# A change to a kernel

A Trainium2 kernel in raw Bass. Each change is traced through the code before it is run; then its result is given, and at the end why.

## The inputs

From the reference program:

~~~python
kernel_name = 'mk_sandwich_d1_jaxref_r2_701821'
_drawn_inputs = setup_inputs
def setup_inputs(seed: int=0):
    np.random.seed(seed)
    _w = jnp.asarray
    def _L0_attn_setup():
        import jax, jax.numpy as jnp
        import numpy as np
        B, S, H, NH = (8, 2048, 512, 16)
        HD = H // NH
        EPS_ATTN = 1e-06
        EPS_LN = 1e-12
        key = jax.random.key(seed)
        ks = jax.random.split(key, 10)
        s = 1.0 / np.sqrt(H)
        return {'input_tensor': jax.random.normal(ks[0], (B, S, H), dtype=jnp.float32), 'attention_mask': jnp.zeros((B, S), dtype=jnp.int32), 'Wq': jax.random.normal(ks[1], (H, H), dtype=jnp.float32) * s, 'bq': jnp.zeros((H,), dtype=jnp.float32), 'Wk': jax.random.normal(ks[2], (H, H), dtype=jnp.float32) * s, 'bk': jnp.zeros((H,), dtype=jnp.float32), 'Wv': jax.random.normal(ks[3], (H, H), dtype=jnp.float32) * s, 'bv': jnp.zeros((H,), dtype=jnp.float32), 'Wd': jax.random.normal(ks[4], (H, H), dtype=jnp.float32) * s, 'bd': jnp.zeros((H,), dtype=jnp.float32), 'gamma': jnp.ones((H,), dtype=jnp.float32), 'beta': jnp.zeros((H,), dtype=jnp.float32)}
    _L0_attn_in = _L0_attn_setup()
    def _L0_ffn_setup():
        import jax, jax.numpy as jnp
        import numpy as np
        B, N, D = (4, 1024, 512)
        SPARSITY = 0.01
        key = jax.random.key(seed)
        k1, k2, k3 = jax.random.split(key, 3)
        x = jax.random.normal(k1, (B, N, D), dtype=jnp.float32)
        spatial = jax.random.normal(k2, (D, D), dtype=jnp.float32) * 0.02
        freq = jnp.fft.fft(spatial, axis=-1)
        k = int(D * SPARSITY)
        mag = jnp.abs(freq)
        kth = jax.lax.top_k(mag, k)[0][:, -1:]
        w_sparse = jnp.where(mag >= kth, freq, 0.0 + 0j)
        bias = jax.random.normal(k3, (D,), dtype=jnp.float32) * 0.01
        return {'x': x, 'w_freq_real': jnp.real(w_sparse).astype(jnp.float32), 'w_freq_imag': jnp.imag(w_sparse).astype(jnp.float32), 'bias': bias}
    _L0_ffn_in = _L0_ffn_setup()
    _d = {'L0_attn_input_tensor': _L0_attn_in['input_tensor'], 'L0_attn_attention_mask': _L0_attn_in['attention_mask'], 'L0_attn_Wq': _L0_attn_in['Wq'], 'L0_attn_bq': _L0_attn_in['bq'], 'L0_attn_Wk': _L0_attn_in['Wk'], 'L0_attn_bk': _L0_attn_in['bk'], 'L0_attn_Wv': _L0_attn_in['Wv'], 'L0_attn_bv': _L0_attn_in['bv'], 'L0_attn_Wd': _L0_attn_in['Wd'], 'L0_attn_bd': _L0_attn_in['bd'], 'L0_attn_gamma': _L0_attn_in['gamma'], 'L0_attn_beta': _L0_attn_in['beta'], 'L0_ffn_w_freq_real': _L0_ffn_in['w_freq_real'], 'L0_ffn_w_freq_imag': _L0_ffn_in['w_freq_imag'], 'L0_ffn_bias': _L0_ffn_in['bias']}
    _x0 = _d['L0_attn_input_tensor']
    _d['L0_attn_input_tensor'] = jax.random.normal(jax.random.fold_in(jax.random.key(seed), 1), (8, 2048, 512), dtype=_x0.dtype)
    del _x0
    return _d
def setup_inputs(seed=0):
    import zlib
    import numpy as np
    out = dict(_drawn_inputs(seed))
    spreads = {'L0_attn_bq': (0.0, 2.0),
     'L0_attn_bk': (0.0, 2.0),
     'L0_attn_bv': (0.0, 0.1),
     'L0_attn_bd': (0.0, 0.1),
     'L0_attn_gamma': (1.0, 0.2),
     'L0_attn_beta': (0.0, 0.1)}
    factors = {'L0_attn_Wq': 8.0, 'L0_attn_Wk': 8.0, 'L0_attn_Wv': 4.908, 'L0_ffn_bias': 21.837}
    for name, (base, spread) in spreads.items():
        noise = np.random.default_rng([zlib.crc32(name.encode()), seed]).standard_normal(out[name].shape)
        drawn = base * np.exp(spread * noise) if base else spread * noise
        out[name] = jnp.asarray(drawn.astype(out[name].dtype))
    for name, factor in factors.items():
        out[name] = (out[name] * factor).astype(out[name].dtype)
    return out
~~~

## The kernel

This version passes the check below. Parts that the changes do not touch are left out, as marked.

~~~python
from contextlib import ExitStack
import concourse.bass as bass
from concourse import mybir
P = 128
TPG = 4
F32 = mybir.dt.float32
F32R = mybir.dt.float32r
I32 = mybir.dt.int32
U32 = mybir.dt.uint32
ALU = mybir.AluOpType
ACT = mybir.ActivationFunctionType
EPS_LN = 1e-5
EPS_INNER = 1e-12
EPS_ATTN = 1e-6
RSQRT_MAGIC = 1597463007
NEWTON = 3
def ticks(i, c):
    return c * 4 + (i - 3)
def two_back(i, c):
    return c * 4 - 4 if i < 2 else c * 4 + (i - 5)
def steps(b, i, c):
    return c * 4 + (i - 3) + b * 3
def back(i, c, n):
    return (i - n, c) if i >= n else (i - n + TPG, c - 1)
def wait(eng, sem, count):
    if isinstance(count, int) and count <= 0:
        return
    eng.wait_ge(sem, count + 1)
def wait_apart(eng, sem, value, settled, least):
    eng.wait_ge(settled, least)
    eng.wait_ge(sem, value + 1)
def build(nc, x, wq, wk, wv, wd, bq, bk, bv, bd, gamma, beta, wr, wi, fbias, dft, consts, spread_f, out):
    ROWS, D = x.shape
    C = D // P
    B = 8
    NG = ROWS // (B * P * TPG)
    NH = 16
    GR = TPG * P
    assert C == 4 and NG == 4 and D == 512 and GR == 512
    with ExitStack() as ctx:
        def sb(name, shape, dt=F32):
            return ctx.enter_context(nc.sbuf_tensor(name, shape, dt))
        def sem(name):
            return ctx.enter_context(nc.semaphore(name))
        def sems(name):
            return [sem(f"{name}{i}") for i in range(TPG)]
# ... lines 47 to 107 left out
        banks = [ctx.enter_context(nc.psum_tensor(f"bank{i}", [P, D], F32)) for i in range(8)]
# ... lines 109 to 114 left out
        def setup_sems(names):
            return [sem(n) for n in names.split()]
        def made_by(names):
            return [sem(n) for n in names.split()]
# ... lines 119 to 138 left out
        def start(eng, made):
            for one in made:
                eng.sem_inc(one, 1)
        chunked = lambda a: a.rearrange("(c p) n -> p c n", p=P)
        block = ctx.enter_context(nc.Block())
        @block.sync
        def _(sp):
            start(sp, by_sp)
            def load_xa(i, c, first_row):
                wait(sp, x1f_ok[i], c - 1)
                sp.dma_start(xa[:, i, :], x[bass.ds(first_row + i * P, P), :]).then_inc(xa_in[i], 16)
            def load_xb(i, c, first_row):
                wait(sp, x2_ok[i], c - 1)
                sp.dma_start(xb[:, i, :], x[bass.ds(first_row + i * P, P), :]).then_inc(xb_in[i], 16)
            def store(i, c, first_row):
                wait(sp, fin_ok, ticks(i, c))
                sp.dma_start(out[bass.ds(first_row + i * P, P), :], x2[:, i, :]).then_inc(out_st[i], 16)
# ... lines 156 to 173 left out
            def batch(b, last):
# ... lines 175 to 177 left out
                for g in range(NG):
                    wrapped = last and g == NG - 1
                    for i in range(TPG):
                        load_xa(i, b * NG + (g + 2), 0 if wrapped else row + (g + 1) * GR)
                for k in range(NG * TPG + TPG):
                    g, i = divmod(k, TPG)
# ... lines 184 to 193 left out
        def _(pool):
# ... lines 195 to 198 left out
            def x1lo(i, c):
                wait(pool, x1hi_ok, ticks(i, c))
                pool.tensor_tensor(x1_lo[i], x1f[:, i, :], x1_hi[i], ALU.subtract).then_inc(x1lo_ok[i], 1)
            def kacc(i, c, b):
                wait(pool, k_ok, ticks(i, c))
                wait(pool, kacc_zero, b + 1)
                if i:
                    wait(pool, kacc_ok, ticks(i - 1, c))
                else:
                    wait(pool, kacc_ok, c * 4 - 4)
                pool.tensor_tensor(k_acc[:], k_acc[:], k_f[:, i % 2, :], ALU.add).then_inc(kacc_ok, 1)
            def affine(i, c):
                wait(pool, n_ok, ticks(i, c))
                pool.tensor_tensor(h[:, i % 2, :], h[:, i % 2, :], gamma_bc[:], ALU.mult).then_inc(gam_ok, 1)
                wait(pool, gam_ok, ticks(i, c))
                pool.tensor_tensor(h[:, i % 2, :], h[:, i % 2, :], beta_bc[:], ALU.add).then_inc(gb_ok, 1)
            def q_low(i, c, g):
                wait(pool, qhi_ok, ticks(i, c))
                s = slice(i * P, (i + 1) * P)
                pool.tensor_tensor(act_T[:, 1, :, s], q_T[:, :, bass.ds(g * GR + i * P, P)], act_T[:, 0, :, s],
                                   ALU.subtract).then_inc(qlo_ok, 1)
# ... lines 220 to 246 left out
        def _(act):
            start(act, by_act)
            def copy(dst, src):
                return act.activation(dst, src, ACT.Copy)
            def make_x1f(i, c):
                wait(act, ln1_ok, c)
                wait(act, x1t_ps[i], c - 1)
                wait(act, x1lo_ok[i], c - 1)
                act.activation(x1f[:, i, :], xa[:, i, :], ACT.Identity, bias=nm1[:, i:i + 1], scale=r1[:, i:i + 1]).then_inc(x1f_ok[i], 1)
            def xt_hi(i, c):
                wait(act, x1t_ps[i], c)
                wait(act, k_ps[i], c - 1)
                copy(act_T[:, 0, :, i * P:(i + 1) * P], t_ps[i % 2][:].rearrange("p (c n) -> p c n", c=C)).then_inc(xthi, 1)
            def exp_q(u, c):
                wait(act, q_ps, ticks(u, c))
                wait(act, q_ok, two_back(u, c))
                act.activation(e_q[:, u % 2, :], mm_ps[u % 2][:], ACT.Relu, bias=nbq_col[:, u:u + 1], scale=-1.0).then_inc(rq_ok, 1)
                wait(act, rq_ok, ticks(u, c))
                act.activation(e_q[:, u % 2, :], e_q[:, u % 2, :], ACT.Exp, scale=-1.0).then_inc(eq_ok, 1)
            def split_x1(i, c, b):
                wait(act, kx_done, c * 4 - 4)
                wait(act, y_ps, b * (NG * TPG))
                wait(act, x1f_ok[i], c)
                copy(x1_hi[i], x1f[:, i, :]).then_inc(x1hi_ok, 1)
            def exp_k(i, c):
                wait(act, k1_ok, ticks(i, c))
                wait(act, k_ok, two_back(i, c))
                act.activation(e_k[:, i % 2, :], k1[:, i % 2, :], ACT.Relu, bias=eps_col[:, 2:3], scale=-1.0).then_inc(rk_ok, 1)
                wait(act, rk_ok, ticks(i, c))
                act.activation(e_k[:, i % 2, :], e_k[:, i % 2, :], ACT.Exp, scale=-1.0).then_inc(ek_ok, 1)
            def split_k(i, c):
                wait(act, k_ok, ticks(i, c))
                wait(act, kx_done, two_back(i, c))
                copy(k_hi[:, i % 2, :], k_f[:, i % 2, :]).then_inc(khi_ok, 1)
            def copy_den(c):
                wait(act, d_ps, c)
                wait(act, dt_ps, c - 1)
                copy(den_sb, den_ps[0:NH, :]).then_inc(den_ok, 1)
            def z_hi(c):
                wait(act, zt_ps, c)
                wait(act, zb_done, c * 4 - 4)
                copy(z_hl[:, 0, :], den_ps[0:NH, :]).then_inc(zhi_ok, 1)
            def q_hi(i, c, g, before):
                wait(act, qp_ok, c * 4)
                wait(act, hs_done, before)
                copy(act_T[:, 0, :, i * P:(i + 1) * P], q_T[:, :, bass.ds(g * GR + i * P, P)]).then_inc(qhi_ok, 1)
            def root(j, i, c):
                wait(act, mv_ok[j], ticks(i, c))
                eps = 0 if j else 1
                act.activation(sd[:, j:j + 1], mv[:, j, 1:2], ACT.Sqrt, bias=eps_col[:, eps:eps + 1]).then_inc(sd_ok[j], 1)
            def normalise(j, dst, src, done):
                act.activation(dst, src, ACT.Identity, bias=nm[:, j:j + 1], scale=rs[:, j:j + 1]).then_inc(done, 1)
            def make_n(i):
                normalise(0, h[:, i % 2, :], h[:, i % 2, :], n_ok)
            def make_u(i):
                normalise(1, h[:, i % 2, :], h[:, i % 2, :], u_ok)
            def make_x3(i, c):
                wait(act, x3t_ps, two_back(i, c))
                normalise(2, x3[:, i % 2, :], x2[:, i, :], x3_ok)
            def x3_hi(i, c):
                wait(act, x3t_ps, ticks(i, c))
                wait(act, y_ps, two_back(i, c))
                copy(x3_T[:, i % 2, 0, :, :], t_ps[i % 2][:].rearrange("p (c n) -> p c n", c=C)).then_inc(x3hi, 1)
            def y_root(i, c):
                wait(act, y_ps, ticks(i, c))
                act.activation(junk, mm_ps[i % 2][:], ACT.Square, accum_out=ssq[:, i % 2:i % 2 + 1]).then_inc(ysq_ok, 1)
                wait(act, ysq_ok, ticks(i, c))
                act.activation(sd_y[:, i % 2:i % 2 + 1], ssq[:, i % 2:i % 2 + 1], ACT.Sqrt, bias=eps_col[:, 0:1], scale=1.0 / D).then_inc(sdy_ok, 1)
            act.wait_ge(pre, 3)
            for n, w in enumerate((w_qT, w_kT)):
                act.wait_ge(w_in3, 16 * (n + 1))
                copy(w[:, 0], x1f[:]).then_inc(split_hi, 1)
            for n in range(C):
                act.wait_ge(m1_ps, 2 * n + 1)
                copy(p_T[:, n, :], banks[0 + 2 * (n % 2)][:]).then_inc(m1_act, 1)
            for n in range(C):
                act.wait_ge(m2_c, n + 1)
                copy(w_m[:, 0, n, :], work[:, 4 + n, :]).then_inc(m2_hi, 1)
            act.wait_ge(setup_done, 1)
            for i in range(TPG):
                make_x1f(i, 1)
            for i in range(TPG):
                xt_hi(i, 1)
            def phase1(c, b, more):
                exp_q(0, c)
                exp_q(1, c)
                split_x1(0, c, b)
                split_x1(1, c, b)
                exp_q(2, c)
                split_x1(2, c, b)
                split_x1(3, c, b)
                exp_q(3, c)
                make_x1f(0, c + 1)
                make_x1f(1, c + 1)
                for i in range(TPG):
                    exp_k(i, c)
                    if i < 2:
                        make_x1f(i + 2, c + 1)
                    if more:
                        xt_hi(i, c + 1)
                    split_k(i, c)
            def slot(i, c, b, prev, coming=None, den=None, z=None):
                one, two, three, four = (back(i, c, n) if prev or i >= n else None for n in (1, 2, 3, 4))
                if coming is not None:
                    q_hi(*coming)
                if den is not None:
                    copy_den(den)
                if two:
                    root(2, *two)
                if three:
                    x3_hi(*three)
                root(0, i, c)
                if one:
                    root(1, *one)
                wait(act, nm_ok, steps(b, i, c))
                make_n(i)
                if z is not None:
                    z_hi(z)
                if four:
                    y_root(*four)
                if one:
                    make_u(one[0])
                if two:
                    make_x3(*two)
            def phase2(c, b, g, prev, more):
                done = c * 4 - 4
                slot(0, c, b, prev, (1, c, g, done), c + 1 if more else None)
                slot(1, c, b, prev, (2, c, g, done), None, c + 1 if more else None)
                slot(2, c, b, prev, (3, c, g, done))
                slot(3, c, b, prev, (0, c + 1, g + 1, c * 4 - 3) if more else None)
            def phase2_end(c, b):
                root(2, 2, c)
                x3_hi(1, c)
                wait(act, nm_ok, steps(b, 0, c + 1))
                make_x3(2, c)
                y_root(0, c)
                x3_hi(2, c)
                y_root(1, c)
                root(1, 3, c)
                wait(act, nm_ok, steps(b, 1, c + 1))
                make_u(3)
                xt_hi(0, c + 1)
                xt_hi(1, c + 1)
                root(2, 3, c)
                wait(act, nm_ok, steps(b, 2, c + 1))
                make_x3(3, c)
                y_root(2, c)
                x3_hi(3, c)
                xt_hi(2, c + 1)
                xt_hi(3, c + 1)
                y_root(3, c)
            with act.Fori(0, B) as b:
                with act.Fori(0, NG - 1) as g:
                    phase1(act.snap(b * NG + g + 1), b, True)
                c3 = act.snap(b * NG + NG)
                phase1(c3, b, False)
                wait(act, kx_done, c3 * 4)
                for j in (0, 2):
                    copy(kx_T[:, j, :], kx_ps[j][:]).then_inc(kx_act, 1)
                c0 = act.snap(b * NG + 1)
                copy_den(c0)
                z_hi(c0)
                for u in range(C):
                    wait(act, kvw_ps, b * C + (u + 1))
                    copy(kvw[:, 0, u, :], banks[u][:]).then_inc(kvwhi, 1)
                q_hi(0, c0, 0, c0 * 4 - 4)
                phase2(c0, b, 0, False, True)
                with act.Fori(1, NG - 1) as g:
                    phase2(act.snap(b * NG + g + 1), b, g, True, True)
                c3 = act.snap(b * NG + NG)
                phase2(c3, b, NG - 1, True, False)
                phase2_end(c3, b)
        @block.vector
        def _(dve):
            start(dve, by_dve)
            dve.wait_ge(w_in2, 16 * 8)
            dve.tensor_scalar(bk1_bc[:], bk1_bc[:], 1.0, None, ALU.add)
            dve.tensor_scalar(bq1_col[:], bq_col[:], 1.0, None, ALU.add)
            dve.tensor_scalar(nbq_col[:], bq_col[:], -1.0, None, ALU.mult)
            dve.wait_ge(w_in, 16 * 6)
            dve.tensor_tensor(cols[:, 0:1], ident[:, 0:1], ident[:, 1:2], ALU.add)
            dve.tensor_tensor(cols[:, 1:2], ident[:, 2:3], ident[:, 3:4], ALU.add).then_inc(cols_ok, 1)
            dve.wait_ge(cols_ok, 1)
            for n in range(2):
                dve.tensor_scalar(pick[:, n, :], ones, cols[:, n:n + 1], None, ALU.mult)
            dve.tensor_copy(spread[:], den_sb.rearrange("h (u n) -> h u n", u=C))
            for n, w in enumerate((w_qT, w_kT)):
                dve.wait_ge(split_hi, n + 1)
                dve.tensor_tensor(w[:, 1], x1f[:], w[:, 0], ALU.subtract).then_inc(split_done, 1)
            for n in range(C):
                dve.wait_ge(m1_ps, 2 * n + 2)
                dve.tensor_copy(r_T[:, n, :], banks[1 + 2 * (n % 2)][:]).then_inc(m1_dve, 1)
            setup_steps = [0]
            def link(ins):
                setup_steps[0] += 1
                ins.then_inc(m2_out, 1)
                dve.wait_ge(m2_out, setup_steps[0])
            def centre(dst, src, scale):
                link(dve.bn_stats(bn[:, 0, :], src))
                link(dve.bn_aggr(mv[:, 0, :], bn[:, 0, :]))
                return dve.tensor_scalar(dst, src, mv[:, 0, 0:1], scale, ALU.subtract, ALU.mult)
            for n in range(C):
                dve.wait_ge(m2_ps, n + 1)
                centre(work[:, 4 + n, :], banks[4 + n % 2][:], 1.0 / D).then_inc(m2_c, 1)
                dve.wait_ge(m2_hi, n + 1)
                link(dve.tensor_tensor(w_m[:, 1, n, :], work[:, 4 + n, :], w_m[:, 0, n, :], ALU.subtract))
            fb, bd_b, acc, hi_f = x1f[:, 0, :], x1f[:, 1, :], x1f[:, 2, :], x1f[:, 3, :]
            dve.wait_ge(w_in3, 16 * 4)
            link(centre(fb, fb, 1.0))
            link(dve.memset(acc, 0.0))
            for n, bias in enumerate((fb, bd_b)):
                link(dve.tensor_copy(bias_rows[:], bias))
                link(dve.tensor_copy(hi_f, bias_rows[:]))
                link(dve.tensor_tensor(bias, bias, hi_f, ALU.subtract))
                for part, row in ((hi_f, 2 * n), (bias, 2 * n + 1)):
                    link(dve.scalar_tensor_tensor(out=acc, in0=part, scalar=ident[:, row:row + 1], in1=acc, op0=ALU.mult, op1=ALU.add))
            dve.tensor_copy(bias_rows[:], acc).then_inc(setup_done, 1)
            def ln1_stats(i, c):
                dve.wait_ge(xa_in[i], c * 16)
                dve.bn_stats(stats[:, i, :], xa[:, i, :]).then_inc(ln1_bn, 1)
            LN1_STEPS = 2 + 3 * NEWTON + 2
            def ln1_finish(c, g=None):
                n = [0]
                def step(ins):
                    n[0] += 1
                    ins.then_inc(dve_ln1, 1)
                    dve.wait_ge(dve_ln1, (c - 1) * LN1_STEPS + n[0])
                dve.wait_ge(ln1_bn, c * 4)
                if g is not None:
                    dve.tensor_copy(r1_all[:, bass.ds(g * TPG, TPG)], r1[:])
                for i in range(TPG):
                    ins = dve.bn_aggr(mv1[:, i, :], stats[:, i, :])
                step(ins)
                v, y, a = nr[:, 0, :], nr[:, 1, :], nr[:, 2, :]
                step(dve.tensor_scalar(v, mv1[:, :, 1], EPS_LN, None, ALU.add))
                step(dve.tensor_scalar(a.bitcast(U32), v.bitcast(U32), 1, None, ALU.logical_shift_right))
                wait(dve, x1f_ok[3], c - 1)
                step(dve.tensor_scalar(y.bitcast(I32), a.bitcast(I32), -1, RSQRT_MAGIC, ALU.mult, ALU.add))
                for s in range(NEWTON):
                    step(dve.scalar_tensor_tensor(out=a, in0=y, scalar=-0.5, in1=v, op0=ALU.mult, op1=ALU.mult))
                    step(dve.tensor_tensor(a, a, y, ALU.mult))
                    last = s == NEWTON - 1
                    step(dve.scalar_tensor_tensor(out=r1[:] if last else y, in0=a, scalar=1.5, in1=y, op0=ALU.add, op1=ALU.mult))
                assert n[0] == LN1_STEPS
                dve.scalar_tensor_tensor(out=nm1[:], in0=mv1[:, :, 0], scalar=-1.0, in1=r1[:], op0=ALU.mult,
                                         op1=ALU.mult).then_inc(ln1_ok, 1)
            def xt_lo(i, c):
                wait(dve, xthi, ticks(i, c))
                s = slice(i * P, (i + 1) * P)
                dve.tensor_tensor(act_T[:, 1, :, s], t_ps[i % 2][:].rearrange("p (c n) -> p c n", c=C),
                                  act_T[:, 0, :, s], ALU.subtract).then_inc(xtlo, 1)
            def q_feature(u, c, g):
                wait(dve, eq_ok, ticks(u, c))
                dve.scalar_tensor_tensor(out=q_T[:, u, bass.ds(g * GR, GR)], in0=mm_ps[u % 2][:], scalar=bq1_col[:, u:u + 1],
                                         in1=e_q[:, u % 2, :], op0=ALU.add, op1=ALU.max).then_inc(q_ok, 1)
            def k_bias(i, c):
                wait(dve, k_ps[i], c)
                wait(dve, ek_ok, two_back(i, c))
                dve.tensor_tensor(k1[:, i % 2, :], mm_ps[i % 2][:], bk1_bc[:], ALU.add).then_inc(k1_ok, 1)
            def k_feature(i, c):
                wait(dve, ek_ok, ticks(i, c))
                wait(dve, kacc_ok, two_back(i, c))
                wait(dve, khi_ok, two_back(i, c))
                dve.tensor_tensor(k_f[:, i % 2, :], e_k[:, i % 2, :], k1[:, i % 2, :], ALU.max).then_inc(k_ok, 1)
            def k_low(i, c):
                wait(dve, khi_ok, ticks(i, c))
                dve.tensor_tensor(k_lo[:, i % 2, :], k_f[:, i % 2, :], k_hi[:, i % 2, :], ALU.subtract).then_inc(klo_ok, 1)
            def phase1(c, g, more):
                for i in range(TPG):
                    ln1_stats(i, c + 1)
                q_feature(0, c, g)
                ln1_finish(c + 1, g)
                for u in range(1, C):
                    q_feature(u, c, g)
                k_bias(0, c)
                for i in range(TPG):
                    k_feature(i, c)
                    if more:
                        xt_lo(i, c + 1)
                    if i + 1 < TPG:
                        k_bias(i + 1, c)
                    k_low(i, c)
            def invert(c):
                wait(dve, dt_ps, c)
                wait(dve, zt_ps, c - 1)
                dve.reciprocal(z_row[:, :, 0:NH], zrow_ps[:, 0:TPG * NH].rearrange("p (t h) -> p t h", h=NH)).then_inc(z_ok, 1)
            def z_low(c):
                wait(dve, zhi_ok, c)
                dve.tensor_tensor(z_hl[:, 1, :], den_ps[0:NH, :], z_hl[:, 0, :], ALU.subtract).then_inc(zlo_ok, 1)
            def q_scaled(u, c, g):
                wait(dve, zb_done, ticks(u, c))
                rows = bass.ds(g * GR, GR)
                dve.tensor_tensor(q_T[:, u, rows], zb_ps[u % 2][:], q_T[:, u, rows], ALU.mult).then_inc(qp_ok, 1)
            def residual(i, c):
                wait(dve, hs_done, ticks(i, c))
                dve.wait_ge(xb_in[i], c * 16)
                wait(dve, r1g_ok, c)
                dve.scalar_tensor_tensor(out=h[:, i % 2, :], in0=xb[:, i, :], scalar=r1_g[:, i:i + 1], in1=hs_ps[i % 2][:],
                                         op0=ALU.mult, op1=ALU.add).then_inc(h_ok, 1)
            def stats_of(j, src):
                dve.bn_stats(bn[:, j, :], src).then_inc(bn_ok[j], 1)
            def moments(j, i, c):
                wait_apart(dve, bn_ok[j], ticks(i, c), pre, 3)
                dve.bn_aggr(mv[:, j, :], bn[:, j, :]).then_inc(mv_ok[j], 1)
            def scales(first, end, root_of, tile, step):
                wait(dve, sd_ok[root_of], tile)
                dve.reciprocal(rs[:, first:end], sd[:, first:end]).then_inc(rs_ok, 1)
                wait(dve, rs_ok, step)
                dve.scalar_tensor_tensor(out=nm[:, first:end], in0=mv[:, first:end, 0], scalar=-1.0, in1=rs[:, first:end],
                                         op0=ALU.mult, op1=ALU.mult).then_inc(nm_ok, 1)
            def add_x(i, c):
                wait(dve, u_ok, ticks(i, c))
                wait(dve, out_st[i], c * 16 - 16)
                dve.tensor_tensor(x2[:, i, :], xb[:, i, :], h[:, i % 2, :], ALU.add).then_inc(x2_ok[i], 1)
            def x3_low(i, c):
                wait(dve, x3hi, ticks(i, c))
                dve.tensor_tensor(x3_T[:, i % 2, 1, :, :], t_ps[i % 2][:].rearrange("p (c n) -> p c n", c=C),
                                  x3_T[:, i % 2, 0, :, :], ALU.subtract).then_inc(x3lo, 1)
            def finish(i, c):
                wait(dve, sdy_ok, ticks(i, c))
                dve.reciprocal(rs_y[:, i % 2:i % 2 + 1], sd_y[:, i % 2:i % 2 + 1]).then_inc(rsy_ok, 1)
                wait(dve, rsy_ok, ticks(i, c))
                dve.scalar_tensor_tensor(out=x2[:, i, :], in0=mm_ps[i % 2][:], scalar=rs_y[:, i % 2:i % 2 + 1],
                                         in1=x2[:, i, :], op0=ALU.mult, op1=ALU.add).then_inc(fin_ok, 1)
            def stats_u(i, c):
                wait(dve, gb_ok, ticks(i, c))
                stats_of(1, h[:, i % 2, :])
            def stats_x2(i, c):
                wait(dve, x2_ok[i], c)
                stats_of(2, x2[:, i, :])
            def slot(i, c, b, prev, z=None):
                one, two, three, four = (back(i, c, n) if prev or i >= n else None for n in (1, 2, 3, 4))
                if two:
                    wait(dve, x2_ok[two[0]], two[1])
                residual(i, c)
                if two:
                    stats_of(2, x2[:, two[0], :])
                wait(dve, h_ok, ticks(i, c))
                stats_of(0, h[:, i % 2, :])
                if two:
                    moments(2, *two)
                if one:
                    stats_u(*one)
                moments(0, i, c)
                if three:
                    x3_low(*three)
                if one:
                    moments(1, *one)
                    scales(0, 3 if two else 2, 1, ticks(*one), steps(b, i, c))
                else:
                    scales(0, 1, 0, ticks(i, c), steps(b, i, c))
                if z is not None:
                    z_low(z)
                if four:
                    finish(*four)
                if one:
                    add_x(*one)
            def phase2(c, b, g, prev, more):
                dve.tensor_copy(r1_g[:], r1_all[:, bass.ds(g * TPG, TPG)]).then_inc(r1g_ok, 1)
                slot(0, c, b, prev)
                if more:
                    invert(c + 1)
                slot(1, c, b, prev, c + 1 if more else None)
                if more:
                    q_scaled(0, c + 1, g + 1)
                    q_scaled(1, c + 1, g + 1)
                slot(2, c, b, prev)
                if more:
                    q_scaled(2, c + 1, g + 1)
                    q_scaled(3, c + 1, g + 1)
                slot(3, c, b, prev)
            def phase2_end(c, b):
                stats_x2(2, c)
                moments(2, 2, c)
                x3_low(1, c)
                scales(2, 3, 2, ticks(2, c), steps(b, 0, c + 1))
                finish(0, c)
                x3_low(2, c)
                finish(1, c)
                stats_u(3, c)
                moments(1, 3, c)
                scales(1, 2, 1, ticks(3, c), steps(b, 1, c + 1))
                xt_lo(0, c + 1)
                add_x(3, c)
                stats_x2(3, c)
                moments(2, 3, c)
                xt_lo(1, c + 1)
                scales(2, 3, 2, ticks(3, c), steps(b, 2, c + 1))
                finish(2, c)
                x3_low(3, c)
                xt_lo(2, c + 1)
                xt_lo(3, c + 1)
                finish(3, c)
            for i in range(TPG):
                ln1_stats(i, 1)
            ln1_finish(1)
            for i in range(TPG):
                xt_lo(i, 1)
            with dve.Fori(0, B) as b:
                with dve.Fori(0, NG - 1) as g:
                    phase1(dve.snap(b * NG + g + 1), g, True)
                c3 = dve.snap(b * NG + NG)
                phase1(c3, NG - 1, False)
                wait(dve, kx_done, c3 * 4)
                for j in (1, 3):
                    dve.tensor_copy(kx_T[:, j, :], kx_ps[j][:]).then_inc(kx_dve, 1)
                mask4 = head_mask.unsqueeze(1).broadcast_to([P, C, P])
                wait(dve, ksum_ps, b + 1)
                dve.scalar_tensor_tensor(out=ksum_h[:], in0=t_ps[1][:, 0:C * NH].rearrange("p (u h) -> p u h", h=NH), scalar=EPS_ATTN,
                                         in1=own_head, op0=ALU.add, op1=ALU.mult).then_inc(ksum_ok, 1)
                c0 = dve.snap(b * NG + 1)
                invert(c0)
                z_low(c0)
                for u in range(C):
                    q_scaled(u, c0, 0)
                wait(dve, kv_ps, b + 1)
                dve.tensor_tensor(kv_T[:], t_ps[0][:].rearrange("p (c n) -> p c n", c=C), mask4, ALU.mult).then_inc(kv_ok, 1)
                for u in range(C):
                    wait(dve, kvwhi, b * C + (u + 1))
                    dve.tensor_tensor(kvw[:, 1, u, :], banks[u][:], kvw[:, 0, u, :], ALU.subtract).then_inc(kvwlo, 1)
                phase2(c0, b, 0, False, True)
                with dve.Fori(1, NG - 1) as g:
                    phase2(dve.snap(b * NG + g + 1), b, g, True, True)
                c3 = dve.snap(b * NG + NG)
                phase2(c3, b, NG - 1, True, False)
                phase2_end(c3, b)
        @block.tensor
        def _(pe):
            start(pe, by_pe)
            def split_product(dst, left_hi, left_lo, right_hi, right_lo, start, stop, **kw):
                pe.matmul(dst, left_hi, right_hi, start=start, stop=False, **kw)
                pe.matmul(dst, left_hi, right_lo, start=False, stop=False, **kw)
                return pe.matmul(dst, left_lo, right_hi, start=False, stop=stop, **kw)
            pe.wait_ge(w_in, 16 * 6)
            for n in range(C):
                o = slice(n * P, (n + 1) * P)
                if n >= 2:
                    pe.wait_ge(m1_act, n - 1)
                    pe.wait_ge(m1_dve, n - 1)
                for bank, right_r, right_i in ((banks[2 * (n % 2)], cosm, sinm), (banks[2 * (n % 2) + 1], sinm, ncos)):
                    for j in range(C):
                        pe.matmul(bank[:], wr_sb[:, j, o], right_r[:, j, :], start=(j == 0), stop=False)
                        mm = pe.matmul(bank[:], wi_sb[:, j, o], right_i[:, j, :], start=False, stop=(j == C - 1))
                    mm.then_inc(m1_ps, 1)
            pe.wait_ge(m1_act, C)
            pe.wait_ge(m1_dve, C)
            for n in range(C):
                o = slice(n * P, (n + 1) * P)
                if n >= 2:
                    pe.wait_ge(m2_c, n - 1)
                for j in range(C):
                    pe.matmul(banks[4 + n % 2][:], p_T[:, j, o], cosm[:, j, :], start=(j == 0), stop=False)
                    mm = pe.matmul(banks[4 + n % 2][:], r_T[:, j, o], sinm[:, j, :], start=False, stop=(j == C - 1))
                mm.then_inc(m2_ps, 1)
            def transpose_x1(i, c):
                wait(pe, x1f_ok[i], c)
                wait(pe, xtlo, two_back(i, c))
                for j in range(C):
                    mm = pe.transpose(t_ps[i % 2][:, j * P:(j + 1) * P], x1f[:, i, j * P:(j + 1) * P], ident)
                mm.then_inc(x1t_ps[i], 1)
            def project_q(u, c, b):
                wait(pe, xtlo, c * 4)
                if u < 2:
                    wait(pe, k1_ok, c * 4 - 4)
                    wait(pe, fin_ok, b * (NG * TPG))
                else:
                    wait(pe, q_ok, ticks(u - 2, c))
                for j in range(C):
                    o = slice(u * P, (u + 1) * P)
                    mm = split_product(mm_ps[u % 2][:], w_qT[:, 0, j, o], w_qT[:, 1, j, o], act_T[:, 0, j, :], act_T[:, 1, j, :],
                                       j == 0, j == C - 1)
                mm.then_inc(q_ps, 1)
            def project_k(i, c):
                if i < 2:
                    wait(pe, q_ok, ticks(i + 2, c))
                else:
                    wait(pe, k1_ok, ticks(i - 2, c))
                for j in range(C):
                    s = slice(i * P, (i + 1) * P)
                    mm = split_product(mm_ps[i % 2][:], act_T[:, 0, j, s], act_T[:, 1, j, s], w_kT[:, 0, j, :], w_kT[:, 1, j, :],
                                       j == 0, j == C - 1)
                mm.then_inc(k_ps[i], 1)
            def outer_kx(i, c, first):
                wait(pe, x1lo_ok[i], c)
                wait(pe, klo_ok, ticks(i, c))
                for j in range(C):
                    o = slice(j * P, (j + 1) * P)
                    mm = split_product(kx_ps[j][:], x1_hi[i][:, o], x1_lo[i][:, o], k_hi[:, i % 2, :], k_lo[:, i % 2, :],
                                       first, False, skip_group_check=True)
                mm.then_inc(kx_done, 1)
            def phase1(c, b, first, more):
                project_q(0, c, b)
                if not first:
                    outer_kx(2, c - 1, False)
                project_q(1, c, b)
                if not first:
                    outer_kx(3, c - 1, False)
                project_q(2, c, b)
                project_q(3, c, b)
                project_k(0, c)
                if more:
                    transpose_x1(0, c + 1)
                project_k(1, c)
                if more:
                    transpose_x1(1, c + 1)
                project_k(2, c)
                if more:
                    transpose_x1(2, c + 1)
                outer_kx(0, c, first)
                project_k(3, c)
                if more:
                    transpose_x1(3, c + 1)
                outer_kx(1, c, False)
            def denominators(c, g):
                wait(pe, qp_ok, c * 4 - 4)
                for u in range(C):
                    mm = pe.matmul(den_ps[0:NH, :], ksum_h[:, u, :], q_T[:, u, bass.ds(g * GR, GR)], start=(u == 0), stop=(u == C - 1))
                mm.then_inc(d_ps, 1)
            def turn_denominators(c):
                wait(pe, den_ok, c)
                pe.matmul(zrow_ps[:, 0:NH], ident, ones[:, 0:NH], start=True, stop=True)
                for t in range(TPG):
                    mm = pe.transpose(zrow_ps[:, t * NH:(t + 1) * NH], den_sb[:, t * P:(t + 1) * P], ident[0:NH, 0:NH])
                mm.then_inc(dt_ps, 1)
            def turn_back(c):
                wait(pe, z_ok, c)
                for t in range(TPG):
                    mm = pe.transpose(den_ps[:, t * P:(t + 1) * P], z_row[:, t, :], ident)
                mm.then_inc(zt_ps, 1)
            def spread_z(u, c):
                wait(pe, zlo_ok, c)
                if u >= 2:
                    wait(pe, qp_ok, ticks(u - 2, c))
                pe.matmul(zb_ps[u % 2][:], spread[:, u, :], z_hl[:, 0, :], start=True, stop=False)
                pe.matmul(zb_ps[u % 2][:], spread[:, u, :], z_hl[:, 1, :], start=False, stop=True).then_inc(zb_done, 1)
            def attention(i, c):
                wait(pe, qlo_ok, ticks(i, c))
                wait(pe, h_ok, two_back(i, c))
                pe.matmul(hs_ps[i % 2][:], pick[:, 1, :], bias_rows[:], start=True, stop=False)
                for u in range(C):
                    s = slice(i * P, (i + 1) * P)
                    mm = split_product(hs_ps[i % 2][:], act_T[:, 0, u, s], act_T[:, 1, u, s], kvw[:, 0, u, :], kvw[:, 1, u, :],
                                       False, u == C - 1)
                mm.then_inc(hs_done, 1)
            def transpose_x3(i, c):
                wait(pe, x3_ok, ticks(i, c))
                wait(pe, x3lo, two_back(i, c))
                for j in range(C):
                    mm = pe.transpose(t_ps[i % 2][:, j * P:(j + 1) * P], x3[:, i % 2, j * P:(j + 1) * P], ident)
                mm.then_inc(x3t_ps, 1)
            def ffn(i, c):
                wait(pe, x3lo, ticks(i, c))
                wait(pe, fin_ok, two_back(i, c))
                pe.matmul(mm_ps[i % 2][:], pick[:, 0, :], bias_rows[:], start=True, stop=False)
                for j in range(C):
                    mm = split_product(mm_ps[i % 2][:], x3_T[:, i % 2, 0, j, :], x3_T[:, i % 2, 1, j, :], w_m[:, 0, j, :], w_m[:, 1, j, :],
                                       False, j == C - 1)
                mm.then_inc(y_ps, 1)
            def phase2(c, g, prev, more):
                if more:
                    denominators(c + 1, g + 1)
                for i in range(TPG):
                    attention(i, c)
                    if more and i == 0:
                        turn_denominators(c + 1)
                    if more and i == 1:
                        turn_back(c + 1)
                    if more and i == 2:
                        spread_z(2, c + 1)
                        spread_z(3, c + 1)
                    if prev or i == 3:
                        transpose_x3(*back(i, c, 3))
                    if prev:
                        ffn(i, c - 1)
                    if more and i == 1:
                        spread_z(0, c + 1)
                        spread_z(1, c + 1)
            def phase2_end(c):
                transpose_x3(1, c)
                ffn(0, c)
                transpose_x3(2, c)
                ffn(1, c)
                wait(pe, x3lo, c * 4 - 1)
                transpose_x1(0, c + 1)
                ffn(2, c)
                transpose_x1(1, c + 1)
                wait(pe, xtlo, c * 4 + 2)
                transpose_x3(3, c)
                transpose_x1(2, c + 1)
                wait(pe, x3lo, c * 4)
                transpose_x1(3, c + 1)
                ffn(3, c)
            pe.wait_ge(setup_done, 1)
            for i in range(TPG):
                transpose_x1(i, 1)
            with pe.Fori(0, B) as b:
                wait(pe, h_ok, b * (NG * TPG))
                wait(pe, qp_ok, b * (NG * TPG))
                phase1(pe.snap(b * NG + 1), b, True, True)
                with pe.Fori(1, NG - 1) as g:
                    phase1(pe.snap(b * NG + g + 1), b, False, True)
                c3 = pe.snap(b * NG + NG)
                phase1(c3, b, False, False)
                outer_kx(2, c3, False)
                outer_kx(3, c3, False)
                wait(pe, kacc_ok, c3 * 4)
                wait(pe, xtlo, c3 * 4)
                for u in range(C):
                    mm = pe.matmul(t_ps[1][:, u * NH:(u + 1) * NH], k_acc[:, u * P:(u + 1) * P], ones[:, 0:NH], start=True, stop=True)
                mm.then_inc(ksum_ps, 1)
                wait(pe, kx_act, b * 2 + 2)
                wait(pe, kx_dve, b * 2 + 2)
                wait(pe, ksum_ok, b + 1)
                c0 = pe.snap(b * NG + 1)
                denominators(c0, 0)
                turn_denominators(c0)
                for u in range(C):
                    if u == 1:
                        turn_back(c0)
                    if u == 3:
                        spread_z(0, c0)
                        spread_z(1, c0)
                    o = slice(u * P, (u + 1) * P)
                    for j in range(C):
                        pe.matmul(t_ps[0][:, o], w_vT[:, j, o], kx_T[:, j, o], start=(j == 0), stop=False)
                    mm = pe.matmul(t_ps[0][:, o], bv_bc[:, o], k_acc[:, o], start=False, stop=True)
                mm.then_inc(kv_ps, 1)
                spread_z(2, c0)
                spread_z(3, c0)
                wait(pe, kv_ok, b + 1)
                wait(pe, qp_ok, c0 * 4)
                for u in range(C):
                    pe.matmul(banks[u][:], kv_T[:, u, :], w_dT[:, u, :], start=True, stop=True).then_inc(kvw_ps, 1)
                wait(pe, kvwlo, b * C + C)
                phase2(c0, 0, False, True)
                with pe.Fori(1, NG - 1) as g:
                    phase2(pe.snap(b * NG + g + 1), g, True, True)
                c3 = pe.snap(b * NG + NG)
                phase2(c3, NG - 1, True, False)
                phase2_end(c3)
def constants():
    import numpy as np
    d = 512
    jk = np.outer(np.arange(d), np.arange(d)) % d
    cos, sin = np.cos(2 * np.pi * jk / d), np.sin(2 * np.pi * jk / d)
    dft = np.stack([cos, sin, -cos]).astype(np.float32)
    own = (np.arange(d) // 32)[:, None] == np.arange(16)[None, :]
    head = np.arange(P) // 32
    consts = np.concatenate([np.eye(P), head[:, None] == head[None, :], np.ones((P, P)),
                             own.reshape(4, P, 16).transpose(1, 0, 2).reshape(P, 64)], axis=1).astype(np.float32)
    return dft, np.ascontiguousarray(consts), np.ascontiguousarray(own.T.astype(np.float32))
def kernel(**inputs):
    import numpy as np
    import concourse.bacc as bacc
    from concourse.bass_utils import run_bass_kernel_spmd
    a = {k[3:]: np.asarray(v) for k, v in inputs.items()}
    x = np.ascontiguousarray(a["attn_input_tensor"]).reshape(-1, 512)
    dft, consts, spread_f = constants()
# ... lines 905 to 913 left out
    aps = {n: nc.dram_tensor(f"{n}_dram", v.shape, F32, kind="ExternalInput").ap() for n, v in arrays.items()}
    out = nc.dram_tensor("out_dram", x.shape, F32, kind="ExternalOutput").ap()
# ... lines 916 to 919 left out
~~~

## The check

Each version is built for the chip and then run in the instruction-level simulator with its race detector on. The run must end, and the outputs must be finite and agree with the reference within bounds. A version can fail by a data race, a semaphore race, a deadlock, NaN or inf, wrong values, a read of memory that it has not written, or a refusal by the build. The simulator fills memory that was never written with NaN and refuses most reads of bytes that still belong to an earlier tile.

## Change 1, to the kernel above

~~~diff
--- before.py
+++ after.py
@@ -373,7 +373,9 @@
                 slot(0, c, b, prev, (1, c, g, done), c + 1 if more else None)
                 slot(1, c, b, prev, (2, c, g, done), None, c + 1 if more else None)
                 slot(2, c, b, prev, (3, c, g, done))
-                slot(3, c, b, prev, (0, c + 1, g + 1, c * 4 - 3) if more else None)
+                slot(3, c, b, prev)
+                if more:
+                    q_hi(0, c + 1, g + 1, c * 4 - 3)
             def phase2_end(c, b):
                 root(2, 2, c)
                 x3_hi(1, c)
@@ -574,58 +576,55 @@
             def stats_x2(i, c):
                 wait(dve, x2_ok[i], c)
                 stats_of(2, x2[:, i, :])
-            def slot(i, c, b, prev, z=None):
+            def slot(i, c, b, prev, z=None, scaled=()):
                 one, two, three, four = (back(i, c, n) if prev or i >= n else None for n in (1, 2, 3, 4))
                 if two:
+                    add_x(*two)
                     wait(dve, x2_ok[two[0]], two[1])
                 residual(i, c)
                 if two:
                     stats_of(2, x2[:, two[0], :])
                 wait(dve, h_ok, ticks(i, c))
                 stats_of(0, h[:, i % 2, :])
+                if one:
+                    stats_u(*one)
                 if two:
                     moments(2, *two)
+                moments(0, i, c)
                 if one:
-                    stats_u(*one)
-                moments(0, i, c)
+                    moments(1, *one)
                 if three:
                     x3_low(*three)
                 if one:
-                    moments(1, *one)
                     scales(0, 3 if two else 2, 1, ticks(*one), steps(b, i, c))
                 else:
                     scales(0, 1, 0, ticks(i, c), steps(b, i, c))
                 if z is not None:
                     z_low(z)
+                for q in scaled:
+                    q_scaled(*q)
                 if four:
                     finish(*four)
-                if one:
-                    add_x(*one)
             def phase2(c, b, g, prev, more):
                 dve.tensor_copy(r1_g[:], r1_all[:, bass.ds(g * TPG, TPG)]).then_inc(r1g_ok, 1)
                 slot(0, c, b, prev)
                 if more:
                     invert(c + 1)
                 slot(1, c, b, prev, c + 1 if more else None)
-                if more:
-                    q_scaled(0, c + 1, g + 1)
-                    q_scaled(1, c + 1, g + 1)
-                slot(2, c, b, prev)
-                if more:
-                    q_scaled(2, c + 1, g + 1)
-                    q_scaled(3, c + 1, g + 1)
-                slot(3, c, b, prev)
+                slot(2, c, b, prev, None, [(u, c + 1, g + 1) for u in (0, 1)] if more else ())
+                slot(3, c, b, prev, None, [(u, c + 1, g + 1) for u in (2, 3)] if more else ())
             def phase2_end(c, b):
+                add_x(2, c)
                 stats_x2(2, c)
                 moments(2, 2, c)
                 x3_low(1, c)
                 scales(2, 3, 2, ticks(2, c), steps(b, 0, c + 1))
                 finish(0, c)
                 x3_low(2, c)
-                finish(1, c)
                 stats_u(3, c)
                 moments(1, 3, c)
                 scales(1, 2, 1, ticks(3, c), steps(b, 1, c + 1))
+                finish(1, c)
                 xt_lo(0, c + 1)
                 add_x(3, c)
                 stats_x2(3, c)
~~~

### Trace

1. The diff in order.
   - ACT `phase2`: `q_hi(0, c + 1, ...)` moves from the head of slot 3 to after it. It touches `act_T`, `q_T`, `qp_ok`, `hs_done`, `qhi_ok`.
   - DVE `slot`, head: `add_x(*two)` is new here and `add_x(*one)` leaves the tail. It touches `h`, `xb`, `x2`, `u_ok`, `out_st`, `x2_ok`.
   - DVE `slot`, middle: `stats_u` goes before `moments(2)`, and `x3_low` goes after both `moments(0)` and `moments(1)`. It touches `bn`, `mv`, `gb_ok`, `x3_T`, `x3hi`, `x3lo`.
   - DVE `slot`, tail: `scaled` runs `q_scaled` after `scales` and before `finish`. It touches `zb_ps`, `q_T`, `zb_done`, `qp_ok`.
   - DVE `phase2`: the pairs (0,1) and (2,3) of `q_scaled` move from before slots 2 and 3 to inside them.
   - DVE `phase2_end`: `add_x(2, c)` comes first, and `finish(1, c)` drops below `scales(1, 2, ...)`.

2. ACT `q_hi(0, c+1)` waits for `qp_ok` at `(c+1)*4`, so all four `q_scaled` of c+1. Those with u=2,3 now sit in DVE slot 3 after `scales`, which waits for `sd_ok[1]` from `root(1, 2, c)` in ACT slot 3. Does ACT reach that root first? With the copy after slot 3, yes. The rest of ACT slot 3 (`nm_ok`, `y_root(3, c-1)`) needs DVE's `scales` and PE's `ffn(3, c-1)`, neither of which needs `qhi_ok` of c+1. The order of `q_low` against `affine` in the Pool body is left out. `act_T` slice 0 is still guarded by `hs_done` at `c*4-3`. This move agrees with the DVE move.

3. `add_x(*two)`: does `h` survive that long? In slot 2, `two` is (0,c) and its half is `h[:, 0]`. The next writer of that half is `residual(2, c)`, which sits behind `wait(dve, x2_ok[two[0]], two[1])`, directly after `add_x`. The read has therefore completed. The value comes from `make_u(0)` in ACT slot 1, counted by `u_ok` at `ticks(0, c)`. `make_n` for tile 2 is held behind `nm_ok` of slot 2, later still.

   For `x2`: `finish(j, c-1)` runs in slot j and `add_x(j, c)` in slot j+2. It waits for `out_st[j]` at `c*16-16`, the store of the previous value. ACT's `make_x3` in slot i waits for `nm_ok` at `steps(b, i, c)`, whose producer follows the x2 statistics. `load_xb` waits for `x2_ok[i]`, so `xb` stays until it is read. The SP interleaving is in the omitted part of `batch`; it is not guessed at.

4. Statistics order: `stats_u(one)` waits for `gb_ok` of tile i-1, fed by `make_n(i-1)` in ACT slot i-1 after `nm_ok` of slot i-1, which DVE has already issued. It writes `bn[:, 1]` only, and the last read of it was `moments(1)` a slot earlier, whose result passed through `mv_ok[1]`, ACT, `sd_ok[1]` and back to `scales`. `moments(2)` writes `mv[:, 2]`, a different row. The Trainium skill's VectorE page warns that its flush does not make a same-engine read after write safe; `moments` keeps its wait on `bn_ok[j]`, so that case is met.

5. `q_scaled(0, c+1)` and the PE stream. PE `phase2` is not touched by the diff. Its body for i == 2 runs:
   - `attention(2, c)`
   - `spread_z(2, c + 1)`, then `spread_z(3, c + 1)`
   - `transpose_x3(*back(i, c, 3))` if `prev`
   - `ffn(2, c-1)` if `prev`

   `spread_z(2, c+1)` has `wait(pe, qp_ok, ticks(u - 2, c))`, here `ticks(0, c+1)` = 4(c+1)-3 = 4c+1. With the initial increment of `start`, the wait is for 4c+2. DVE has given 4c through group c, so `q_scaled(0, c+1)` must run first. That used to precede DVE slot 2. What stands before it in DVE slot 2 now?

6. First trip: b=0, c=1, `prev` False, `more` True. In DVE slot 2, `three` is None, since i=2 is below 3. The slot does `add_x(0,1)`, `residual(2,1)`, the statistics and `scales`, then `q_scaled(0,2)` and `q_scaled(1,2)`. `residual(2,1)` needs `attention(2,1)`, issued by PE before `spread_z`. PE then waits for `qp_ok` at 6 and gets it. `spread_z(0)` and `spread_z(1)` came at the end of PE's i=1, after `z_low(2)` in DVE slot 1, so `zb_done` is met. In slot 3, `three` is (0,1); PE's `transpose_x3(0,1)` at i=3 follows `attention(3,1)` and needs only `x3_ok` from ACT slot 2. The trip completes.

7. Second trip: `Fori(1, NG - 1)`, g=1, c=2, `prev` and `more` True. In DVE slot 2, `three` is `back(2, 2, 3)` = (3,1).
   - DVE reaches `x3_low(3, 1)`, which does `wait(dve, x3hi, ticks(3, 1))`, the fourth `x3hi`.
   - `x3_hi(3, 1)` in ACT slot 2 does `wait(act, x3t_ps, ticks(3, 1))`, the fourth transpose.
   - That transpose is PE's `transpose_x3(*back(2, 2, 3))` = (3,1), in i=2, placed after `spread_z(2, 3)`.
   - `spread_z(2, 3)` waits for `qp_ok` at `ticks(0, 3)` = 9, so 10 with the offset.
   - Groups 1 and 2 gave 8 plus the initial 1, so the semaphore holds 9. The tenth comes from `q_scaled(0, 3)`, in DVE slot 2 after `x3_low(3, 1)`.

   Could another line supply either count? The printed `transpose_x3(3, ...)` outside `phase2` is in `phase2_end`, not reached yet. `qp_ok` is incremented only in `q_scaled`, by DVE. Nothing else breaks the ring.

8. Is the ring independent of `x3_low`'s place alone? `scales` in DVE slot 2 waits for `sd_ok[1]`; ACT's `root(1, 1, 2)` comes after `x3_hi(3, 1)` in ACT program order. ACT is therefore blocked before that root as well, which gives a second path through the same PE wait. PE issues its stream in order, so the transpose cannot pass the semaphore wait of the earlier matmul.

9. Remaining places. `q_scaled(2)` and `q_scaled(3)` in slot 3 wait for `spread_z(2)` and `spread_z(3)`, already behind PE's i=2; nothing in PE's i=3 waits for them. `finish(1, c)` in `phase2_end` now follows `scales(1, 2, ...)`. That `scales` waits for ACT's `root(1, 3, c)`, issued after `y_root(1, c)`, and PE's `ffn(1, c)` needs no `finish(1, c)`, so no new ring appears. No allocation or operand changes.

10. Weighing: the moves of `add_x`, the statistics and `q_hi` close. The move of `q_scaled(0)` behind `x3_low` forms a ring of DVE, ACT and PE at b=0, c=2, slot 2, on every schedule. The printed lines show no race met before it in the first group. The forecast is that the run stops there with all three engines waiting.

Verdict before the run: it deadlocks (chance of passing: 3 in 100).

### Result

The version deadlocked.

~~~text
DeadlockException: Deadlock detected!
simulate(): machine quiescent with 13 timeline(s) still parked — deadlock:
  Core 0: ACT waits for PE, PE waits for DVE, DVE waits for ACT.
  The program has branches, so an instruction said to be still to come may never run.
  Core 0: ACT is stuck at I-1180 (EventSemaphore, just before kernel.py:250): x3t_ps (Sem203) is 4 and must be >= 5. PE I-3523 (Matmult, kernel.py:794) adds 1 on each pass of its loop, and PE is stuck in that loop at I-3696; 11 more instructions would add to it.
  Core 0: PE is stuck at I-3696 (Matmult, kernel.py:779): qp_ok (Sem175) is 9 and must be >= 10. DVE I-1929 (TensorTensor, kernel.py:541) adds 1 on each pass of its loop, and DVE is stuck in that loop at I-2227; 11 more instructions would add to it.
  Core 0: DVE is stuck at I-2227 (TensorTensor, kernel.py:565): x3hi (Se
~~~

## Trying a fix

Step 7 found it: `x3t_ps` 4 of 5, `qp_ok` 9 of 10; the DVE message is cut at `x3hi`. A repair must let `transpose_x3(3, c-1)` precede PE's `qp_ok` wait; moving `spread_z(2)` and `spread_z(3)` does so and keeps `q_scaled` behind `scales`.

~~~diff
--- before.py
+++ after.py
@@ -811,11 +811,11 @@
                     if more and i == 1:
                         turn_back(c + 1)
-                    if more and i == 2:
-                        spread_z(2, c + 1)
-                        spread_z(3, c + 1)
                     if prev or i == 3:
                         transpose_x3(*back(i, c, 3))
                     if prev:
                         ffn(i, c - 1)
+                    if more and i == 2:
+                        spread_z(2, c + 1)
+                        spread_z(3, c + 1)
                     if more and i == 1:
                         spread_z(0, c + 1)
~~~

The transpose needs `x3_ok` from ACT slot 1 and `x3lo` from DVE slot 0, and `ffn(2, c-1)` needs `x3lo` from slot 1, so neither needs `q_scaled(0, c+1)`. ACT then reaches `root(1)`, DVE passes `scales`, and `spread_z` gets its count. Slot 3 meets both spreads already issued. Every wait and count stays. The remaining risk is the left-out SP and Pool order against the later `add_x` and `q_hi`, and unprinted bank aliases. Chance of passing: 85 in 100.

The patched version passed the check.

The run confirms that the ring is gone, with no other fault found; the patched version was not run on a chip. The patch cures it and keeps all of change 1. It gives up issuing two spreads ahead of `transpose_x3` and `ffn` at PE's `i == 2`. "A repair must let" is too strong: running `scaled` ahead of `x3_low(*three)` and `scales` would also supply the count, untested and against the change's order.

## Why change 1 failed

Each engine's stream meets its semaphore waits in program order. PE's old order already put `spread_z(2, c + 1)` before `transpose_x3(*back(i, c, 3))`. It was safe because `q_scaled(0, ...)` and `q_scaled(1, ...)` ran before DVE slot 2. A chip would hang too, since the ring is made of the kernel's own waits; the Trainium skill's page on debugging hangs lists unsatisfiable semaphore waits as a cause.

The trace in hindsight. The forecast was right. Step 7 decided it, with counts that match the message. Step 8 rightly adds a second path through `scales`, so moving `x3_low` alone behind `scales` would not have freed the slot. The patched version keeps the moved `add_x`, statistics, `q_hi` and `finish(1, c)`, so the simulator found no fault in what steps 2, 3 and 4 closed, nor in step 9's `finish(1, c)`. It still issues the two spreads at PE's `i == 2`, so step 9's remark on them applies to the passing run as well. Step 3 left the SP order open and step 2 the Pool order, because those lines are left out; the pass settles both for the simulator only. No second fault showed.

To carry over. When an instruction that feeds another engine's wait is moved later, past waits of its own engine, list what the waiting engine issues after that wait, and check on every kind of trip, the steady state included, that none of it is needed, directly or through other engines, by the waits now in front of the moved instruction. The first trip may skip the edge that closes the ring.
